# A change to a kernel

A Trainium2 kernel in raw Bass. Each change is traced through the code before it is run; then its result is given, and at the end why.

## The inputs

From the reference program:

~~~python
kernel_name = 'mk_recurrent_d1_jaxref_r4_5720d6'
~~~

The reference program's inputs, by name, type and shape:

~~~text
L0_attn_x: float32 [2, 2048, 256]
L0_attn_Ws: float32 [16, 256]
L0_attn_bs: float32 [16]
L0_attn_Wi: float32 [16, 256]
L0_attn_bi: float32 [16]
L0_attn_Wo: float32 [256, 16]
L0_attn_bo: float32 [256]
L0_attn_Wg: float32 [256, 256]
L0_attn_bg: float32 [256]
L0_attn_ln_w: float32 [256]
L0_attn_ln_b: float32 [256]
L0_attn_A: float32 [16, 16]
L0_ffn_input_ids: int32 [2, 128]
L0_ffn_gate_w: float32 [16, 256]
L0_ffn_gate_b: float32 [16]
L0_ffn_w13: float32 [16, 256, 256]
L0_ffn_w2: float32 [16, 256, 128]
L0_ffn_w13_s: float32 [256, 256]
L0_ffn_w2_s: float32 [256, 128]
~~~

## The kernel

This version passes the check below. Parts that the changes do not touch are left out, as marked.

~~~python
import concourse.bass as bass
from concourse import mybir
from contextlib import ExitStack
import numpy as np
class Counter:
    def __init__(self, handle, unit=1):
        self.handle, self.unit, self.value = handle, unit, 0
    def give(self):
        self.value += self.unit
        return self, self.value
class Queue:
    def __init__(self, counter):
        self.steps, self.counter = [], counter
    def do(self, make, *marks, counter=None, quiet=False):
        mark = None if quiet else (counter or self.counter).give()
        self.steps.append((make, marks, mark))
        return mark
    def emit(self, engine):
        reached = {}
        for make, marks, mark in self.steps:
            for sig, value in marks:
                if reached.get(sig.handle.name, 0) < value:
                    engine.wait_ge(sig.handle, value)
                    reached[sig.handle.name] = value
            instruction = make(engine)
            if mark is not None:
                instruction.then_inc(mark[0].handle, mark[0].unit)
def recurrent_gated_moe(nc: bass.Bass, x, w13t, w2t, router_wt, router_b, gate_wt, gate_b_row, state_wt, input_wt,
# ... lines 29 to 31 left out
    ALU, ACT, AX = mybir.AluOpType, mybir.ActivationFunctionType, mybir.AxisListType
    P = 128
    T, D = x.shape
    KD = D // P
    NT = T // P
    E = router_wt.shape[2]
    N = rec_at.shape[0]
    F = w2t.shape[0]
    TOPK = 4
    ROUTE_SCALE = 2.5
    EPS = 1e-5
    BT = 4
    NB = NT // BT
    BW = BT * P
    G = P // N
    L = 16
    C = BW // L
    SEQS = 2
    XS, WS = 16.0, 64.0
    DESCALE = 1.0 / (XS * WS)
    NBLK = T * TOPK // P + E
    NPAIR = NBLK // 2
    WG, W2 = KD * 2 * F, D
    WE = 2 * WG + 2 * W2
    STAGES = 4
    SPLIT3 = ((0, 0), (0, 1), (1, 0))
    ctx = ExitStack()
    with ctx:
        def sb(name, shape, dt=f32):
            return ctx.enter_context(nc.sbuf_tensor(name, shape, dt))
        def sem(name, unit=1):
            return Counter(ctx.enter_context(nc.semaphore(name)), unit)
        x_sb = sb("x_sb", [P, NT, D])
        mix_sb = sb("mix_sb", [P, NT, D])
        w_all = sb("w_all", [P, E, WE], f16)
        w_shared = sb("w_shared", [P, WE], f16)
        w_stage = sb("w_stage", [P, STAGES, WG + W2])
        xT = sb("xT", [P, 2, KD, T], f16)
        xn_f = sb("xn_f", [P, BT, D])
        xn_parts = sb("xn_parts", [P, 2, BT, 2, D], f16)
        zn_f = sb("zn_f", [P, BT, D])
        zn_parts = sb("zn_parts", [P, BT, 2, D], f16)
        zT = sb("zT", [P, 2, KD, BW], f16)
        mean_var = sb("mean_var", [P, NT, 2])
        var2 = sb("var2", [P, 2, NT])
        root2 = sb("root2", [P, 2, NT])
# ... lines 78 to 99 left out
        H = [sb(f"H{i}", [P, C, L]) for i in range(2)]
# ... lines 101 to 113 left out
        def scratch_of(width, pattern=None, dt=f32, rows=P, **dims):
            v = scratch[0:rows, at[0]:at[0] + width]
            at[0] += width
            assert at[0] <= NT * D
            v = v if dt is f32 else v.bitcast(dt)
            return v.rearrange(pattern, **dims) if pattern else v
        iota_4 = scratch_of(NBLK * TOPK // 2, "p (s k) -> p s k", dt=f16, k=TOPK)
        scores = scratch_of(NT * E, "p (n e) -> p n e", e=E)
        idx_h = scratch_of(NT * TOPK // 2, "p (n k) -> p n k", dt=f16, k=TOPK)
        chosen = scratch_of(TOPK * NT * E // 2, "p (n k e) -> p n k e", dt=f16, k=TOPK, e=E)
        chosen_any = scratch_of(NT * E // 2, "p (n e) -> p n e", dt=f16, e=E)
        chosen_2 = scratch_of(2 * BT * E, "p (n k e) -> p n k e", dt=f16, n=2 * BT, k=2)
        chosen_group = scratch_of(E // 2, dt=f16)
        chosen_before = scratch_of((NB // 2 + 1) * E // 2, "p (b e) -> p b e", dt=f16, e=E)
        slot_e = scratch_of(NT * E, "p (n e) -> p n e", e=E)
        slot_f = scratch_of(NT * TOPK, "p (n k) -> p n k", k=TOPK)
# ... lines 130 to 154 left out
        HOT_RING = 5
# ... lines 156 to 159 left out
        def stage_of(width, pattern=None, **dims):
            v = stages[:, used[0]:used[0] + width]
            used[0] += width
            assert used[0] <= STAGES * (WG + W2)
            return v.rearrange(pattern, **dims) if pattern else v
        gate_f = stage_of(KD * D, "p (k d) -> p k d", k=KD)
        state_f = stage_of(2 * KD * N, "p (i k n) -> p i k n", i=2, k=KD)
# ... lines 167 to 171 left out
        bias_part = stage_of(3 * D)[0:1].bitcast(bf16).rearrange("p (j b d) -> p j b d", j=3, b=2)
        sh_silu = xn_parts[:, 0, 0:2, :, :].rearrange("p b i d -> p (b i d)").bitcast(f32)
        sh_h = xn_parts[:, 0, 2:4, :, :].rearrange("p b i d -> p (b i d)").bitcast(f32)
        sh_parts = xn_parts[:, 1, 0:2, :, :].rearrange("p b i d -> p b (i d)")
        sh_y = xn_f[:, :, :].rearrange("p (s b) d -> p s b d", s=2)
        PW = 2 * 2 * D
        xg_T = xn_parts[:, 0, :, :, :].rearrange("p b i d -> p (b i d)").rearrange("p (s w) -> p s w", w=PW)
        silu_sb = xn_parts[:, 1, 0:2, :, :].rearrange("p b i d -> p (b i d)").bitcast(f32)\
            .rearrange("p (s b f) -> p s b f", s=2, b=2)
        h_sb = xn_parts[:, 1, 2:4, :, :].rearrange("p b i d -> p (b i d)").bitcast(f32)\
            .rearrange("p (s b f) -> p s b f", s=2, b=2)
        XG_RING, YS_RING = 8, 4
# ... lines 184 to 188 left out
        outw_p = xT_flat[:, o_at:o_at + 2 * G * D].rearrange("p (i g d) -> p i g d", i=2, g=G)
        outw_c = zn_f[:, 0, :].bitcast(f16).rearrange("p (i d) -> p i d", i=2)
        FIN_RING = 8
        fin_ring = w_all[:, :, :].rearrange("p e w -> p (e w)")[:, 0:FIN_RING * 2 * (TOPK + 1) * D].bitcast(f32)\
            .rearrange("p (r k d) -> p r k d", r=FIN_RING, k=TOPK + 1)
        bank = [ctx.enter_context(nc.psum_tensor(f"bank{i}", [P, 512], f32)) for i in range(8)]
        s_pe, s_act, s_dve, s_pool = sem("pe_done"), sem("act_done"), sem("dve_done"), sem("pool_done")
        pe, act, dve, pool, sync = Queue(s_pe), Queue(s_act), Queue(s_dve), Queue(s_pool), Queue(None)
        def load(dst, src, name, *marks, queue=None):
            return (queue or sync).do(lambda e: e.dma_start(dst, src), *marks, counter=sem(name, 16))
        XL = 4
        x_view = x.rearrange("(n p) d -> p n d", p=P)
        x_in = [load(x_sb[:, n:n + XL, :], x_view[:, n:n + XL, :], f"x_in{n}") for n in range(0, NT, XL)]
        router_in = load(router_f[:, :, :], router_wt, "router_in", queue=act)
        rb_in = load(router_bias[:, :], router_b.broadcast_to([P, E]), "rb_in", queue=act)
        lnw_in = load(lnw_sb[:, :], ln_w, "lnw_in", queue=act)
        lnb_in = load(lnb_sb[:, :], ln_b, "lnb_in", queue=act)
        sb_in = load(sbias[:, 0:1], state_b, "sb_in", queue=act)
        ib_in = load(sbias[:, 1:2], input_b, "ib_in", queue=act)
        def diagonal(t, fill_base, zeroed, width=P):
            return pool.do(lambda e: e.affine_select(out=t, in_=t, compare_op=ALU.not_equal, fill=1.0, base=fill_base,
                                                     pattern=[[-1, width]], channel_multiplier=1), zeroed)
# ... lines 211 to 226 left out
        ROW_SHIFT, ROW_BASE = 13, 127 << 10
        def iota(t, pattern, base, step):
            return pool.do(lambda e: e.iota(t, pattern=pattern, base=base, channel_multiplier=step,
                                            allow_small_or_imprecise_dtypes=True))
# ... lines 231 to 243 left out
        ORDER_E = (E, *range(E))
        def load_weights(n):
            e_idx, i = ORDER_E[n], n % STAGES
            staged[n] = (
                sync.do(lambda q: q.dma_start(stage[i][:, 0:WG], w13t[:, e_idx, :]), *stage_free[i], counter=s_w13[i]),
                sync.do(lambda q: q.dma_start(stage[i][:, WG:WG + W2], w2t[:, e_idx, :]), *stage_free[i], counter=s_w2[i]))
        def split_weights(n):
            e_idx, st = ORDER_E[n], stage[n % STAGES]
            dst = w_shared[:, :] if e_idx == E else w_all[:, e_idx, :]
            marks = []
            for hi, lo, src in ((dst[:, 0:WG], dst[:, WG:2 * WG], st[:, 0:WG]),
                                (dst[:, 2 * WG:2 * WG + W2], dst[:, 2 * WG + W2:WE], st[:, WG:WG + W2])):
                w = act.do(lambda q, src=src: q.activation(src, src, ACT.Copy, scale=WS), *staged[n])
                h = act.do(lambda q, hi=hi, src=src: q.activation(hi, src, ACT.Copy), w)
                marks.append(pool.do(lambda q, hi=hi, lo=lo, src=src: q.tensor_tensor(lo, src, hi, ALU.subtract), h))
            stage_free[n % STAGES], w_ready[e_idx] = (marks[1],), (h, marks[1])
            if n + STAGES <= E:
                load_weights(n + STAGES)
        for n in range(STAGES):
            load_weights(n)
        SB = NT // 4
        rstd_ready, stats_of = [], {}
        def norm_stats(q):
            r = slice(q * SB, (q + 1) * SB)
            for n in range(q * SB, (q + 1) * SB):
                st = dve.do(lambda e, n=n: e.bn_stats(stats[:, n, :], x_sb[:, n, :]), x_in[n // XL])
            for n in range(q * SB, (q + 1) * SB):
                mv = dve.do(lambda e, n=n: e.bn_aggr(mean_var[:, n, :], stats[:, n, :]), st)
            v = mean_var[:, r, 1]
            a = dve.do(lambda e: e.tensor_scalar(var2[:, 0, r], v, 1.0, EPS, ALU.mult, ALU.add), mv)
            b = dve.do(lambda e: e.tensor_scalar(var2[:, 1, r], v, 1.0 + EPS, EPS * EPS, ALU.mult, ALU.add), mv)
            stats_of[q] = act.do(lambda e: e.activation(root2[:, :, r], var2[:, :, r], ACT.Sqrt), a, b)
        def norm_scale(q):
            r = slice(q * SB, (q + 1) * SB)
            y = dve.do(lambda e: e.reciprocal(rstd2[:, :, r], root2[:, :, r]), stats_of[q])
            y = dve.do(lambda e: e.tensor_tensor(newton[:, :, r], rstd2[:, :, r], rstd2[:, :, r], ALU.mult), y)
            y = dve.do(lambda e: e.tensor_tensor(newton[:, :, r], newton[:, :, r], var2[:, :, r], ALU.mult), y)
            y = dve.do(lambda e: e.tensor_scalar(newton[:, :, r], newton[:, :, r], -0.5 * XS, 1.5 * XS, ALU.mult, ALU.add), y)
            rstd_ready.append(dve.do(lambda e: e.tensor_tensor(rstd2[:, :, r], rstd2[:, :, r], newton[:, :, r], ALU.mult), y))
        TP = [bank[0], bank[1]]
        tp = {"n": 0, "free": [(), ()]}
        def transposed(src_of, dst, ready, engine, *extra):
            s = tp["n"] % 2
            tb = TP[s][:, :].bitcast(f16)
            for j in range(2 * BT):
                t = pe.do(lambda e, j=j: e.transpose(tb[:, j * P:(j + 1) * P], src_of(j), ident_h[:, :]),
                          idh, *ready, *tp["free"][s], quiet=j < 2 * BT - 1)
            view = tb.rearrange("p (k t) -> p k t", k=KD) if len(dst.shape) == 3 else tb
            copy = (lambda e: e.activation(dst, view, ACT.Copy)) if engine is act else (lambda e: e.tensor_copy(dst, view))
            ev = engine.do(copy, t, *extra)
            tp["free"][s], tp["n"] = (ev,), tp["n"] + 1
            return t, ev
        ROUTE = [bank[2], bank[7]]
        parts_free, xf_free, xT_ready, xp_out, xn_made = [(), ()], [(), ()], {}, [], {}
        s_xp = [sem(f"x_parts_out{i}", 16) for i in range(2)]
        xp_view = x_parts_dram.rearrange("(n p) (i d) -> p n i d", p=P, i=2)
        def x_norm(b):
            ready, s = rstd_ready[b * BT // SB], b % 2
            xf = (xn_f, zn_f)[s]
            for i in range(BT):
                nx = dve.do(lambda e, n=b * BT + i, i=i: e.tensor_scalar(xf[:, i, :], x_sb[:, n, :], mean_var[:, n, 0:1],
                                                                         rstd2[:, 0, n:n + 1], ALU.subtract, ALU.mult),
                            ready, *xf_free[s])
            xh = act.do(lambda e: e.activation(xn_parts[:, s, :, 0, :], xf[:, :, :], ACT.Copy), nx, *parts_free[s])
            xl = pool.do(lambda e: e.tensor_tensor(xn_parts[:, s, :, 1, :], xf[:, :, :], xn_parts[:, s, :, 0, :],
                                                   ALU.subtract), xh, *parts_free[s])
            xf_free[s], xn_made[b] = (xl,), (xh, xl)
            xp_out.append(sync.do(lambda e: e.dma_start(xp_view[:, b * BT:(b + 1) * BT, :, :], xn_parts[:, s, :, :, :]), xl,
                                  counter=s_xp[s]))
        def x_transpose(b):
            s, made = b % 2, []
            for part in range(2):
                t, ev = transposed(lambda j, part=part: xn_parts[:, s, j % BT, part, (j // BT) * P:(j // BT + 1) * P],
                                   xT[:, part, :, b * BW:(b + 1) * BW], (xn_made[b][part],), dve if part else act)
                made.append(ev)
            parts_free[s] = (t, xp_out[b])
            xT_ready[b] = tuple(made)
        R, RANK = {"scored": {}}, bank[3]
        def route_batch(b):
            cols = slice(b * BT * E, (b + 1) * BT * E)
            order = [(pa, pw, k) for k in range(KD) for pa in range(2) for pw in range(2)]
            for n in range(b * BT, (b + 1) * BT):
                for j, (pa, pw, k) in enumerate(order):
                    rt = pe.do(lambda e, n=n, j=j, pa=pa, pw=pw, k=k:
                               e.matmul(ROUTE[b % 2][:, n * E:(n + 1) * E], xT[:, pa, k, n * P:(n + 1) * P],
                                        router_p[:, pw, k, :], start=j == 0, stop=j == len(order) - 1),
                               *xT_ready[b], r_lo, *R["scored"].get(b - 2, ()), quiet=j < len(order) - 1)
            R["sc"] = act.do(lambda e: e.activation(scores[:, :, :].rearrange("p n e -> p (n e)")[:, cols], ROUTE[b % 2][:, cols],
                                                    ACT.Sigmoid, scale=DESCALE), rt)
            R["scored"][b] = (R["sc"],)
        GT = 2 * BT
        NG = NT // GT
        def choose(g):
            r, first = slice(g * GT, (g + 1) * GT), g * GT
            bi = dve.do(lambda e: e.tensor_tensor(biased[:, r, :], scores[:, r, :],
                                                  router_bias[:, None, :].to_broadcast([P, GT, E]), ALU.add),
                        *R["scored"][2 * g + 1], rb_in)
            for n in range(first, first + GT):
                mx = dve.do(lambda e, n=n: e.max(top8[:, n, :], biased[:, n, :]), bi)
            for n in range(first, first + GT):
                ix = dve.do(lambda e, n=n: e.max_index(idx8[:, n, :], top8[:, n, :], biased[:, n, :]), mx)
            m = dve.do(lambda e: e.tensor_copy(idx_h[:, r, :], idx8[:, r, 0:TOPK]), ix)
            m = dve.do(lambda e: e.tensor_tensor(
                chosen[:, r, :, :].rearrange("p n k e -> p (n k) e"),
                idx_h[:, r, :].rearrange("p n k -> p (n k)")[:, :, None].to_broadcast([P, GT * TOPK, E]),
                iota_e[:, None, :].to_broadcast([P, GT * TOPK, E]), ALU.is_equal), m, iotas[1])
            def add(out_, a, c, *marks):
                return dve.do(lambda e: e.tensor_tensor(out_, a, c, ALU.add), *marks)
            m = add(chosen_2[:, :, :, :], chosen[:, r, 0:2, :], chosen[:, r, 2:4, :], m)
            any_ = add(chosen_any[:, r, :], chosen_2[:, :, 0, :], chosen_2[:, :, 1, :], m)
            m = add(chosen_2[:, 0:4, 0, :], chosen_any[:, first:first + 4, :], chosen_any[:, first + 4:first + 8, :], any_)
            m = add(chosen_2[:, 0:2, 1, :], chosen_2[:, 0:2, 0, :], chosen_2[:, 2:4, 0, :], m)
            m = add(chosen_group if g else chosen_before[:, 1, :], chosen_2[:, 0, 1, :], chosen_2[:, 1, 1, :], m)
            if g:
                m = add(chosen_before[:, g + 1, :], chosen_before[:, g, :], chosen_group, m)
            R["before", g + 1], R["any", g] = m, any_
        def rank(g):
            first = g * GT
            out_of = RANK[:, first * E:(first + GT) * E]
            pe.do(lambda e: e.matmul(out_of, before_h[:, :], chosen_any[:, first:first + GT, :].rearrange("p n e -> p (n e)"),
                                     start=True, stop=False), R["any", g], before_ready, quiet=True)
            if g:
                pe.do(lambda e: e.matmul(out_of.rearrange("p (t e) -> p t e", e=E), ones_h[:, :],
                                         chosen_before[:, g:g + 1, :].to_broadcast([P, GT, E]), start=False, stop=False),
                      R["before", g], ones_ready[2], quiet=True)
            for i in range(GT - 1):
                R["rank"] = pe.do(lambda e, i=i: e.matmul(
                    RANK[:, (first + i + 1) * E:(first + GT) * E].rearrange("p (t e) -> p t e", e=E), ones_h[:, :],
                    chosen_any[:, first + i:first + i + 1, :].to_broadcast([P, GT - 1 - i, E]), start=False,
                    stop=i == GT - 2), ones_ready[2], quiet=i < GT - 2)
        SG, SU, SY = bank[4], bank[5], [bank[0], bank[1]]
        shared = {"free": [(), ()], "up_free": (), "parts_read": (), "h": (), "y_free": [(), ()], "out": []}
        s_sy = [sem(f"shared_y_out{i}", 16) for i in range(2)]
        ysh_view = ys_dram.rearrange("(n p) d -> p n d", p=P)
        def shared_up(b):
            for half, bk in ((0, SG), (1, SU)):
                steps = [(k, px, pw) for k in range(KD) for px, pw in SPLIT3]
                for j, (k, px, pw) in enumerate(steps):
                    m = pe.do(lambda e, half=half, bk=bk, j=j, k=k, px=px, pw=pw:
                              e.matmul(bk[:, :], w_shared[:, pw * WG + (2 * k + half) * F:pw * WG + (2 * k + half + 1) * F],
                                       xT[:, px, k, b * BW:(b + 1) * BW], start=j == 0, stop=j == len(steps) - 1),
                              *w_ready[E], *xT_ready[b], *shared["up_free"], quiet=j < len(steps) - 1)
                if half == 0:
                    sg = act.do(lambda e: e.activation(sh_silu, SG[:, :], ACT.Silu, scale=DESCALE), m, *shared["up_free"], *xp_out[-2:])
            shared["up"] = (m, sg)
        def shared_hidden(b):
            m, sg = shared["up"]
            hf = dve.do(lambda e: e.scalar_tensor_tensor(out=sh_h, in0=SU[:, :], scalar=DESCALE, in1=sh_silu,
                                                         op0=ALU.mult, op1=ALU.mult), m, sg, *shared["h"])
            shared["up_free"] = (hf,)
            hh = act.do(lambda e: e.activation(sh_parts[:, 0, :], sh_h, ACT.Copy), hf, *shared["parts_read"])
            shared["h"] = (hh, pool.do(lambda e: e.tensor_tensor(sh_parts[:, 1, :], sh_h, sh_parts[:, 0, :], ALU.subtract),
                                       hh))
        def shared_down(b):
            for half, bk in enumerate(SY):
                for i2 in range(2):
                    i = half * 2 + i2
                    for j, (ph, pw) in enumerate(SPLIT3):
                        m = pe.do(lambda e, i=i, i2=i2, j=j, ph=ph, pw=pw, bk=bk:
                                  e.matmul(bk[:, i2 * D:(i2 + 1) * D], sh_parts[:, ph, i * P:(i + 1) * P],
                                           w_shared[:, 2 * WG + pw * W2:2 * WG + (pw + 1) * W2], start=j == 0,
                                           stop=j == 2), *shared["h"], *tp["free"][0], *tp["free"][1],
                                  *shared["free"][half], quiet=not (i2 == 1 and j == 2))
                ev = act.do(lambda e, half=half, bk=bk: e.activation(sh_y[:, half, :, :],
                                                                     bk[:, :].rearrange("p (b d) -> p b d", b=2),
                                                                     ACT.Copy, scale=1.0 / WS), m,
                            *shared["y_free"][half], *xf_free[0])
                o = sync.do(lambda e, half=half: e.dma_start(ysh_view[:, b * BT + half * 2:b * BT + half * 2 + 2, :],
                                                             sh_y[:, half, :, :]), ev, counter=s_sy[half])
                shared["y_free"][half] = (o,)
                shared["free"][half] = (ev,)
            shared["last"], shared["parts_read"] = m, (m,)
        norm_stats(0)
        entry_ready = dve.do(lambda e: e.tensor_scalar(entry[:, :, :].bitcast(i32), entry[:, :, :].bitcast(i32), ROW_SHIFT,
                                                       None, ALU.logical_shift_left), iotas[2])
        entry_ready = dve.do(lambda e: e.tensor_copy(entry_h[:, :, :], entry[:, :, :]), entry_ready)
        norm_stats(1)
        norm_scale(0)
        for b in range(NB + 3):
            if b < NB:
                x_norm(b)
            if b < 2:
                norm_stats(b + 2)
            if b < 3:
                norm_scale(b + 1)
            if 0 <= b - 1 < NB:
                x_transpose(b - 1)
            if 0 <= b - 2 < NB:
                route_batch(b - 2)
            if b < NB:
                split_weights(b)
            if b >= 5 and b % 2:
                rank((b - 5) // 2)
            if b == NB + 2:
                shared_up(0)
            if b >= 4 and b % 2 == 0:
                choose((b - 4) // 2)
        shared_hidden(0)
        rank(NG - 1)
        SMALL, TABLE = bank[6], bank[7]
        def route_blocks():
            c = pe.do(lambda e: e.matmul(SMALL[0:E, 0:1], chosen_before[:, NG, :], ones_h[:, 0:1], start=True, stop=True),
                      R["before", NG])
            m = dve.do(lambda e: e.tensor_scalar(count_i[0:E, 0:1], SMALL[0:E, 0:1], float(P - 1), None, ALU.add), c)
            m = dve.do(lambda e: e.tensor_scalar(count_i[0:E, 1:2], count_i[0:E, 0:1], 7, None,
                                                 ALU.arith_shift_right), m)
            m = dve.do(lambda e: e.tensor_copy(nblk_f[0:E, :], count_i[0:E, 1:2]), m)
            nb = dve.do(lambda e: e.tensor_copy(nblk_h[0:E, :], nblk_f[0:E, 0:1].to_broadcast([E, P])), m)
            pe.do(lambda e: e.matmul(SMALL[:, 32:32 + E], nblk_h[0:E, :], tri_h[:, 1, :], start=True, stop=True), nb,
                  tri_ready, quiet=True)
            be = pe.do(lambda e: e.matmul(SMALL[0:E, 64:65], tri_h[:, 0, :], nblk_h[0:E, 0:1], start=True, stop=True))
            bs = dve.do(lambda e: e.tensor_copy(blk_start[:, :], SMALL[:, 32:32 + E]), be)
            be = dve.do(lambda e: e.tensor_copy(blk_end[0:E, :], SMALL[0:E, 64:65]), be)
            R["slot_e"] = dve.do(lambda e: e.scalar_tensor_tensor(
                out=slot_e[:, :, :], in0=blk_start[:, None, :].to_broadcast([P, NT, E]), scalar=float(P),
                in1=RANK[:, :].rearrange("p (n e) -> p n e", e=E), op0=ALU.mult, op1=ALU.add), bs, R["rank"])
            d = dve.do(lambda e: e.tensor_scalar(ended[0:E, :], iota_blk[0:E, :], blk_end[0:E, 0:1], None, ALU.is_ge), be)
            R["eb"] = pe.do(lambda e: e.matmul(SMALL[0:1, 128:128 + NBLK], ones_col[0:E, :], ended[0:E, :], start=True,
                                               stop=True), d, ones_ready[0])
        def pick(dst, src, ready):
            m = dve.do(lambda e: e.tensor_tensor(picked[:, :, :, :], chosen[:, :, :, :],
                                                 src[:, :, None, :].to_broadcast([P, NT, TOPK, E]), ALU.mult), ready)
            return dve.do(lambda e: e.tensor_reduce(dst[:, :, :].rearrange("p n k -> p (n k)"),
                                                    picked[:, :, :, :].rearrange("p n k e -> p (n k) e"), AX.X, ALU.add), m)
        def route_slots():
            m = pick(slot_f, slot_e[:, :, :], R["slot_e"])
            m = dve.do(lambda e: e.tensor_copy(slot_i, slot_f[:, :, :].rearrange("p n k -> p (n k)")), m)
            a = dve.do(lambda e: e.tensor_scalar(part_i[:, 0, :], slot_i, P - 1, None, ALU.bitwise_and), m)
            b = dve.do(lambda e: e.tensor_scalar(part_i[:, 1, :], slot_i, 7, None, ALU.arith_shift_right), m)
            dve.do(lambda e: e.tensor_copy(slot_lo[:, :, :].rearrange("p n k -> p (n k)"), part_i[:, 0, :]), a)
            R["slots"] = dve.do(lambda e: e.tensor_copy(slot_hi[:, :, :].rearrange("p n k -> p (n k)"), part_i[:, 1, :]), b)
        hot_free = [()] * HOT_RING
        def table_tile(n):
            r = n % HOT_RING
            def each(src, width):
                return src[:, n, None, :].to_broadcast([P, width, TOPK])
            hi = dve.do(lambda e: e.tensor_tensor(hi_hot[:, r, :, :], iota_4[:, :, :], each(slot_hi, NBLK), ALU.is_equal),
                        R["slots"], iotas[0], *hot_free[r])
            lo = dve.do(lambda e: e.tensor_tensor(lo_hot[:, r, :, :], iota_4[:, 0:P, :], each(slot_lo, P), ALU.is_equal),
                        R["slots"], *hot_free[r])
            R["hot", n] = (hi, lo)
        def table_product(n):
            r, (hi, lo) = n % HOT_RING, R["hot", n]
            lo = dve.do(lambda e: e.tensor_tensor(lo_hot[:, r, :, :], lo_hot[:, r, :, :],
                                                  entry_h[:, n, None, :].to_broadcast([P, P, TOPK]), ALU.mult), lo,
                        entry_ready)
            for k in range(TOPK):
                m = pe.do(lambda e, k=k: e.matmul(TABLE[:, 0:NBLK], lo_hot[:, r, :, k], hi_hot[:, r, :, k],
                                                  start=n == 0 and k == 0, stop=n == NT - 1 and k == TOPK - 1),
                          hi, lo, quiet=k < TOPK - 1)
            hot_free[r] = (m,)
            R["table"] = m
# ... lines 496 to 509 left out
        def pick_weights(i):
            q = NT // 4
            r = slice(i * q, (i + 1) * q)
            m = dve.do(lambda e: e.tensor_tensor(picked[:, r, :, :], chosen[:, r, :, :],
                                                 scores[:, r, None, :].to_broadcast([P, q, TOPK, E]), ALU.mult), R["table"])
            R["topk_w"] = dve.do(lambda e: e.tensor_reduce(topk_w[:, r, :].rearrange("p n k -> p (n k)"),
                                                           picked[:, r, :, :].rearrange("p n k e -> p (n k) e"), AX.X,
                                                           ALU.add), m)
        def route_weights():
            m = R["topk_w"]
            m = dve.do(lambda e: e.tensor_reduce(norm[:, :], topk_w[:, :, :], AX.X, ALU.add), m)
            m = dve.do(lambda e: e.reciprocal(norm[:, :], norm[:, :]), m)
            m = dve.do(lambda e: e.tensor_tensor(topk_w[:, :, :], topk_w[:, :, :],
                                                 norm[:, :, None].to_broadcast([P, NT, TOPK]), ALU.mult), m)
            R["weights"] = dve.do(lambda e: e.tensor_scalar(topk_w[:, :, :], topk_w[:, :, :], ROUTE_SCALE / WS, None,
                                                            ALU.mult), m)
        MID = P - N
        def load_small():
            free = tuple(m for marks in stage_free for m in marks)
            gate_in = load(gate_f, gate_wt, "gate_in", *free)
            state_in = load(state_f[:, 0, :, :], state_wt, "state_in", *free)
            input_in = load(state_f[:, 1, :, :], input_wt, "input_in", *free)
            gb_in = load(bias_in[:, 0, :], gate_b_row, "gb_in", *free)
            ob_in = load(bias_in[:, 1, :], out_b_row, "ob_in", *free)
            R["small"] = (gate_in, state_in, input_in, gb_in, ob_in)
# ... lines 535 to 547 left out
        def state_bias_sum():
            srep = R["state_rep"]
            for k in range(KD):
                mm = pe.do(lambda e, k=k: e.matmul(SMALL[:, 0:1], state_rep[:, k, :, :].rearrange("p g n -> p (g n)"),
                                                   lnb_sb[:, k:k + 1], start=k == 0, stop=k == KD - 1), srep, lnb_in, R["experts"])
            b = dve.do(lambda e: e.tensor_tensor(state_bias[:, :], sbias[:, 0:1], sbias[:, 1:2], ALU.add), sb_in, ib_in)
            R["state_bias"] = dve.do(lambda e: e.tensor_tensor(state_bias[:, :], state_bias[:, :], SMALL[:, 0:1], ALU.add),
                                     b, mm)
# ... lines 556 to 574 left out
        def gate_weights():
            mm = R["gate_bias_product"]
            for k in range(KD):
                gw = dve.do(lambda e, k=k: e.tensor_scalar(gate_f[:, k, :], gate_f[:, k, :], lnw_sb[:, k:k + 1], WS,
                                                           ALU.mult, ALU.mult), mm, lnw_in)
            hi = dve.do(lambda e: e.tensor_copy(gate_p[:, 0, :, :], gate_f[:, :, :]), gw)
            R["gate_w"] = dve.do(lambda e: e.tensor_tensor(gate_p[:, 1, :, :], gate_f[:, :, :], gate_p[:, 0, :, :],
                                                           ALU.subtract), hi)
        U, GATE = bank[6], bank[7]
        Z = {"f": xf_free[1], "parts": (), "T": (), "gate": ()}
        gate_ready = {}
        def z_norm(b):
            ready = rstd_ready[b * BT // SB]
            for i in range(BT):
                Z["zn"] = dve.do(lambda e, n=b * BT + i, i=i: e.tensor_scalar(
                    zn_f[:, i, :], x_sb[:, n, :], mean_var[:, n, 0:1], rstd2[:, 1, n:n + 1], ALU.subtract, ALU.mult),
                    ready, *Z["f"])
        def z_hi(b):
            Z["hi"] = act.do(lambda e: e.activation(zn_parts[:, :, 0, :], zn_f[:, :, :], ACT.Copy), Z["zn"], *Z["parts"])
        def z_lo(b):
            lo = dve.do(lambda e: e.tensor_tensor(zn_parts[:, :, 1, :], zn_f[:, :, :], zn_parts[:, :, 0, :],
                                                  ALU.subtract), Z["hi"], *Z["parts"])
            Z["f"], Z["made"] = (lo,), (Z["hi"], lo)
        def z_transpose(b, part):
            t, ev = transposed(lambda j: zn_parts[:, j % BT, part, (j // BT) * P:(j // BT + 1) * P], zT[:, part, :, :],
                               (Z["made"][part],), act if part == 0 else dve, *Z["T"])
            Z["parts"] = (t,)
            Z.setdefault("ev", []).append(ev)
        def z_input(b):
            ready, Z["ev"] = tuple(Z["ev"][-2:]), []
            Z["ready"] = ready
            steps = [(k, pz, pw) for k in range(KD) for pz, pw in SPLIT3]
            for j, (k, pz, pw) in enumerate(steps):
                R["u"] = pe.do(lambda e, j=j, k=k, pz=pz, pw=pw:
                               e.matmul(U[:, :], state_pad[:, pw, k, MID - b * N:MID - b * N + P], zT[:, pz, k, :],
                                        start=b == 0 and j == 0, stop=b == NB - 1 and j == len(steps) - 1),
                               *ready, R["state_w"], R["state_bias"], quiet=j < len(steps) - 1)
        def z_gate(b, half):
            for i2 in range(2):
# ... lines 614 to 620 left out
                gm = pe.do(lambda e, i2=i2: e.matmul(GATE[:, i2 * D:(i2 + 1) * D], ones_row3[:, :], bias_rows[:, 0, :],
                                                     start=False, stop=True), R["bias_rows"], ones_ready[1])
            n = b * BT + half * 2
            gs = act.do(lambda e: e.activation(mix_sb[:, n:n + 2, :].rearrange("p n d -> p (n d)"), GATE[:, :],
                                               ACT.Tanh, scale=0.5 * DESCALE), gm, R["weights"])
            Z["gate"], Z["T"] = (gs,), (gm,)
            gate_ready[n] = gate_ready[n + 1] = gs
        def u_done():
            R["u_sb"] = act.do(lambda e: e.activation(u_sb[:, :, :].rearrange("p c j -> p (c j)"), U[:, :], ACT.Identity,
                                                      bias=state_bias[:, 0:1], scale=DESCALE), R["u"], R["state_bias"])
        SP = [bank[6], bank[7]]
        scan = {"tanh": None, "n": 0, "start": None, "free": None}
        def scan_step(p, j):
            if scan["free"] is None:
                scan["free"] = [(R["u_sb"],), Z["gate"]]
            n = scan["n"]
            sp, first = SP[n % 2], p == 0 and j == 0
            a = pe.do(lambda e: e.matmul(sp[:, 0:C], ident_f[:, :], u_sb[:, :, j], start=True, stop=first), idf,
                      R["u_sb"], *scan["free"][n % 2])
            if not first:
                h = H[p][:, :, j - 1] if j else start[p - 1][:, :]
                a = pe.do(lambda e: e.matmul(sp[:, 0:C], rec_bd[:, :], h, start=False, stop=True), rec_in,
                          scan["tanh"] if j else scan["start"])
            t = act.do(lambda e: e.activation(H[p][:, :, j], sp[:, 0:C], ACT.Tanh), a)
            scan["tanh"], scan["n"], scan["free"][n % 2] = t, n + 1, (t,)
        def scan_shift(p):
            n = scan["n"]
            sp = SP[n % 2]
            m = pe.do(lambda e: e.matmul(sp[:, 0:1], shift_f[:, :], H[p][:, C - 1:C, L - 1], start=True, stop=True),
                      shift_ready, scan["tanh"], *scan["free"][n % 2])
            dve.do(lambda e: e.tensor_copy(start[p][:, 1:C], H[p][:, 0:C - 1, L - 1]), scan["tanh"])
            b = dve.do(lambda e: e.tensor_copy(start[p][:, 0:1], sp[:, 0:1]), m)
            scan["n"], scan["start"], scan["free"][n % 2] = n + 1, b, (b,)
        def scan_check():
            n = scan["n"]
            sp = SP[n % 2]
            d = dve.do(lambda e: e.tensor_tensor(differ[:, :], start[0][:, :], start[1][:, :], ALU.not_equal), scan["start"])
            d = dve.do(lambda e: e.tensor_reduce(differ_max[:, :], differ[:, :], AX.X, ALU.add), d)
            m = pe.do(lambda e: e.matmul(sp[0:1, 0:1], differ_max[:, :], ones_col[:, :], start=True, stop=True), d,
                      ones_ready[0], *scan["free"][n % 2])
            R["flag"] = dve.do(lambda e: e.tensor_copy(flag[:, :], sp[0:1, 0:1]), m)
        GU, HT, YP = [bank[2], bank[3]], bank[4], bank[5]
        s_xg = [sem(f"x_gathered{i}", 16) for i in range(XG_RING)]
        s_ys = [sem(f"y_scattered{i}", 16) for i in range(YS_RING)]
        M = {"gathered": {}, "xg_read": {}, "xT": {}, "gu": {}, "gu_free": {}, "h": {}, "ht_free": (), "yp_free": (),
             "scattered": {}, "down": {}, "ys": {}, "hf": {}, "htc": {}, "hT": {}}
        expert_value = {}
        def gather(n):
            free = (M["xg_read"][n - XG_RING],) if n >= XG_RING else (shared["last"], *xp_out)
            for j in range(2):
                M["gathered"][n] = pool.do(lambda e, j=j: e.indirect_dma_start(
                    out=x_ring[:, n % XG_RING, j, :], out_offset=None, in_=x_parts_dram,
                    in_offset=bass.IndirectOffsetOnAxis(ap=token_of[:, 2 * n + j:2 * n + j + 1], axis=0)),
                    R["tokens"], *free, counter=s_xg[n % XG_RING])
        def scatter(n):
            for j in range(2):
                M["scattered"][n] = pool.do(lambda e, j=j: e.indirect_dma_start(
                    out=y_dram, out_offset=bass.IndirectOffsetOnAxis(ap=row_of[:, 2 * n + j:2 * n + j + 1], axis=0),
                    in_=y_ring[:, n % YS_RING, j, :], in_offset=None), R["rows"], M["ys"][n],
                    counter=s_ys[n % YS_RING])
        VL = 8
        def load_experts(b0):
            def make(e):
                loads, values = nc.values_load_multi_w_load_instructions(
                    expert_of[0:1, b0:b0 + VL], engines=[e.engine], min_val=0, max_val=E - 1,
                    skip_runtime_bounds_check_because="a count of at most E experts, clamped to E - 1 on the chip")
                for i, v in enumerate(values):
                    expert_value[b0 + i] = v
                return loads[-1]
            pe.do(make, R["experts"], quiet=True)
        def pair_x(n):
            s = n % 2
            free = (M["gu"][n - 2],) if n >= 2 else (shared["last"],)
            t, M["xT"][n] = transposed(lambda j: x_ring[:, n % XG_RING, j // 4, (j % 4) * P:(j % 4 + 1) * P],
                                       xg_T[:, s, :], (M["gathered"][n],), dve, *free)
            M["xg_read"][n] = t
        def pair_up(n):
# ... lines 698 to 710 left out
            gv = gu[:, :].rearrange("p (b f) -> p b f", b=2)
            sg = act.do(lambda e: e.activation(silu_sb[:, n % 2, :, :], gv[:, :, 0:F], ACT.Silu, scale=DESCALE),
                        M["gu"][n], *M["hf"].get(n - 2, ()))
            hf = dve.do(lambda e: e.scalar_tensor_tensor(out=h_sb[:, n % 2, :, :], in0=gv[:, :, F:2 * F], scalar=DESCALE,
# ... lines 715 to 717 left out
        def pair_split(n):
            hf, = M["gu_free"][n]
            hh = act.do(lambda e: e.activation(h_parts[:, n % 2, :, 0, :], h_sb[:, n % 2, :, :], ACT.Copy), hf,
                        *M["htc"].get(n - 2, ()))
            hl = dve.do(lambda e: e.tensor_tensor(h_parts[:, n % 2, :, 1, :], h_sb[:, n % 2, :, :],
                                                  h_parts[:, n % 2, :, 0, :], ALU.subtract), hh)
            M["h"][n], M["hf"][n] = (hh, hl), (hl,)
        def pair_h(n):
            tb = HT[:, :].bitcast(f16)
            for q in range(4):
                t = pe.do(lambda e, q=q: e.transpose(tb[:, q * P:(q + 1) * P], h_parts[:, n % 2, q // 2, q % 2, :],
                                                     ident_h[:, :]), *M["h"][n], *M["ht_free"], quiet=q < 3)
            M["htc"][n] = (t,)
            c = dve.do(lambda e: e.tensor_copy(hT_sb[:, n % 2, :, :, :].rearrange("p b i f -> p (b i f)"), tb[:, 0:4 * P]),
                       t, *((M["down"][n - 2],) if n >= 2 else ()))
            M["ht_free"], M["hT"][n] = (c,), c
        def pair_down(n):
            for j in range(2):
                for i, (ph, pw) in enumerate(SPLIT3):
                    m = pe.do(lambda e, b=2 * n + j, j=j, i=i, ph=ph, pw=pw: e.matmul(
                        YP[:, j * D:(j + 1) * D], hT_sb[:, n % 2, j, ph, :],
                        w_all[:, bass.ds(expert_value[b], 1), 2 * WG + pw * W2:2 * WG + (pw + 1) * W2],
                        start=i == 0, stop=i == 2), M["hT"][n], *M["yp_free"], quiet=not (i == 2 and j == 1))
            M["down"][n] = m
            r = n % YS_RING
            free = (M["scattered"][n - YS_RING],) if n >= YS_RING else ()
            y = act.do(lambda e: e.activation(y_ring[:, r, :, :].rearrange("p b d -> p (b d)"), YP[:, :], ACT.Copy),
                       m, *free)
            M["yp_free"], M["ys"][n] = (y,), y
        fb = {k: ctx.enter_context(nc.semaphore(f"fb_{k}")) for k in ("sum", "state", "next", "copied", "end_act", "end_dve")}
        def differs(eng):
            flag_ready = R["flag"]
            eng.wait_ge(flag_ready[0].handle, flag_ready[1])
            return eng.value_load(flag[0:1, 0:1], min_val=0, max_val=P * C)
        def take(eng, s):
            eng.wait_ge(s, 1)
            eng.sem_inc(s, -1)
        PASSES = T // SEQS // L - 1
        def fallback_pe(eng):
            v = differs(eng)
            with eng.If(v != 0):
                with eng.Fori(0, PASSES):
                    for j in range(L):
                        eng.matmul(SP[0][:, 0:C], ident_f[:, :], u_sb[:, :, j], start=True, stop=False)
                        h = H[1][:, :, j - 1] if j else start[1][:, :]
                        eng.matmul(SP[0][:, 0:C], rec_bd[:, :], h, start=False, stop=True).then_inc(fb["sum"], 1)
                        take(eng, fb["state"])
# ... lines 765 to 769 left out
        def fallback_act(eng):
            v = differs(eng)
            with eng.If(v != 0):
                with eng.Fori(0, PASSES):
                    for j in range(L):
                        take(eng, fb["sum"])
                        eng.activation(H[1][:, :, j], SP[0][:, 0:C], ACT.Tanh).then_inc(fb["state"], 1)
                take(eng, fb["end_act"])
        def fallback_dve(eng):
            v = differs(eng)
            with eng.If(v != 0):
                with eng.Fori(0, PASSES):
                    take(eng, fb["next"])
                    eng.tensor_copy(start[1][:, 1:C], H[1][:, 0:C - 1, L - 1])
                    eng.tensor_copy(start[1][:, 0:1], SP[1][:, 0:1]).then_inc(fb["copied"], 1)
                take(eng, fb["end_dve"])
        def general_recurrence():
            for q, steps in ((pe, fallback_pe), (act, fallback_act), (dve, fallback_dve)):
                q.do(steps, quiet=True)
        O = {"free": [(), ()]}
        Hv = [H_p[:, i, :, :].rearrange("p c j -> p (c j)") for i in range(2)]
        def out_weights():
            outw_in = sync.do(lambda e: e.dma_start(zn_f[:, 1, :], out_wt), *Z["f"], counter=sem("outw_in", 16))
            zero = pool.do(lambda e: e.memset(outw_p[:, :, :, :], 0.0), shared["last"])
            hi = dve.do(lambda e: e.tensor_scalar(outw_c[:, 0, :], zn_f[:, 1, :], WS, None, ALU.mult), outw_in)
            lo = dve.do(lambda e: e.scalar_tensor_tensor(out=outw_c[:, 1, :], in0=zn_f[:, 1, :], scalar=WS,
                                                         in1=outw_c[:, 0, :], op0=ALU.mult, op1=ALU.subtract), hi)
            s_ow = sem("outw_placed", 16)
            for g in range(G):
                O["w"] = sync.do(lambda e, g=g: e.dma_start(outw_p[g * N:(g + 1) * N, :, g, :],
                                                            outw_c[g * N:(g + 1) * N, :, :]), lo, zero, counter=s_ow)
        def state_parts():
            hh = act.do(lambda e: e.activation(H_p[:, 0, :, :], H[1][:, :, :], ACT.Copy, scale=XS), R["flag"])
            O["h"] = (hh, dve.do(lambda e: e.scalar_tensor_tensor(out=H_p[:, 1, :, :], in0=H[1][:, :, :], scalar=XS,
                                                                  in1=H_p[:, 0, :, :], op0=ALU.mult, op1=ALU.subtract), hh))
        def out_mix(n):
            ob, g, i = SP[n % 2], n // BT, n % BT
            for j, (ph, pw) in enumerate(SPLIT3):
                pe.do(lambda e, j=j, ph=ph, pw=pw, ob=ob, g=g, i=i:
                      e.matmul(ob[:, 0:D], Hv[ph][:, i * P:(i + 1) * P], outw_p[:, pw, g, :], start=j == 0, stop=False),
                      *O["h"], O["w"], *O["free"][n % 2], quiet=True)
            om = pe.do(lambda e, ob=ob: e.matmul(ob[:, 0:D], ones_row3[:, :], bias_rows[:, 1, :], start=False, stop=True),
                       R["bias_rows"])
            q = dve.do(lambda e: e.tensor_scalar(xn_f[:, n % BT, :], x_sb[:, n, :], mean_var[:, n, 0:1],
                                                 rstd2[:, 0, n:n + 1], ALU.subtract, ALU.mult),
                       *shared["y_free"][0], *shared["y_free"][1], *O.get(("q", n - BT), ()))
            a = dve.do(lambda e: e.scalar_tensor_tensor(out=mix_sb[:, n, :], in0=mix_sb[:, n, :], scalar=1.0,
                                                        in1=ob[:, 0:D], op0=ALU.add, op1=ALU.mult), om, gate_ready[n])
            O["free"][n % 2] = (a,)
            O["mix", n] = dve.do(lambda e: e.scalar_tensor_tensor(
                out=mix_sb[:, n, :], in0=mix_sb[:, n, :], scalar=0.5 * DESCALE * XS, in1=xn_f[:, n % BT, :], op0=ALU.mult,
                op1=ALU.add), a, q)
            O["q", n] = (O["mix", n],)
        route_blocks()
        shared_down(0)
        shared_up(1)
        route_slots()
        shared_hidden(1)
        shared_down(1)
        ahead = 2
        for n in range(NT):
            table_tile(n)
            if n:
                table_product(n - 1)
            b = ahead + n // 5
            if n % 5 == 0 and b < NB:
                shared_up(b)
            if n % 5 == 3 and b < NB:
                shared_hidden(b)
            if n % 5 == 1 and ahead < b <= NB:
                shared_down(b - 1)
            if n % 3 == 0 and NB + n // 3 <= E:
                split_weights(NB + n // 3)
        table_product(NT - 1)
        finish_table()
        all_w = w_ready[E - 1]
        gu_first = (R["sc"], R["slot_e"])
        M["yp_free"], M["ht_free"] = shared["up_free"], shared["up_free"]
        tp["free"] = list(shared["free"])
        SLOTS = 3
        load_small()
        side = [None, (pick_weights, 0), None, (pick_weights, 1), None, (pick_weights, 2), None, (pick_weights, 3), None,
                (state_weights,), None, (state_bias_sum,), (z_norm, 0), None, (z_hi, 0), (bias_weights,), None,
                (z_lo, 0), (route_weights,), None, (gate_weights,), None, (z_transpose, 0, 0), (z_transpose, 0, 1), None]
        for b in range(NB):
            more = b + 1 < NB
            side += [(z_input, b), (z_norm, b + 1) if more else None, (z_gate, b, 0), (z_hi, b + 1) if more else None,
                     (z_gate, b, 1), (z_lo, b + 1) if more else None, None]
            side += [(z_transpose, b + 1, 0), (z_transpose, b + 1, 1), None] if more else []
        side += [(u_done,), None]
        for p in range(2):
            side += [(scan_step, p, j) for j in range(L)] + [(scan_shift, p)]
        side += [(out_weights,), (scan_check,), None, None, None, (general_recurrence,), (state_parts,), None, None]
        room = SLOTS * NPAIR - len(side)
        assert room >= NT
        for n in range(NT):
            side += [(out_mix, n)] + [None] * (room * (n + 1) // NT - room * n // NT - 1)
        def beside(slot):
            if slot < len(side) and side[slot] is not None:
                step, *args = side[slot]
                step(*args)
        AHEAD = XG_RING - 2
        for n in range(AHEAD):
            gather(n)
        pair_x(0)
        pair_x(1)
        pair_up(0)
        pair_split(0)
        for n in range(NPAIR + 1):
            if n + AHEAD < NPAIR:
                gather(n + AHEAD)
            if n >= 2:
                scatter(n - 2)
            if n + 2 < NPAIR:
                pair_x(n + 2)
            beside(SLOTS * n)
            if n + 1 < NPAIR:
                pair_up(n + 1)
                pair_split(n + 1)
            beside(SLOTS * n + 1)
            if n < NPAIR:
                pair_h(n)
            beside(SLOTS * n + 2)
            if n >= 1:
                pair_down(n - 1)
        scatter(NPAIR - 1)
        all_scattered = [M["scattered"][n] for n in range(NPAIR - YS_RING, NPAIR)]
        s_yin = [sem(f"y_in{i}", 16) for i in range(FIN_RING)]
        y_view = y_dram[0:T * TOPK, :].rearrange("(n p k) d -> p n k d", p=P, k=TOPK)
        s_out = [sem(f"out_stored{i}", 16) for i in range(FIN_RING)]
        o_view = out.rearrange("(n p) d -> p n d", p=P)
        last_pe = M["down"][NPAIR - 1]
        stored, y_in, finished = {}, {}, []
        def load_results(n):
            r = n % FIN_RING
            free = (stored[n - FIN_RING],) if n >= FIN_RING else (last_pe,)
            sync.do(lambda e: e.dma_start(fin_ring[:, r, TOPK, :], ysh_view[:, n, :]),
                    *shared["y_free"][0], *shared["y_free"][1], *free, counter=s_yin[r])
            y_in[n] = sync.do(lambda e: e.dma_start(fin_ring[:, r, 0:TOPK, :], y_view[:, n, :, :]), *all_scattered,
                              counter=s_yin[r])
        def result(n):
            r = n % FIN_RING
            acc, c = fin_ring[:, r, TOPK, :], y_in[n]
            for k in range(TOPK):
                c = dve.do(lambda e, k=k: e.scalar_tensor_tensor(
                    out=acc, in0=fin_ring[:, r, k, :], scalar=topk_w[:, n, k:k + 1], in1=acc, op0=ALU.mult, op1=ALU.add),
                    c, R["weights"])
            sg = act.do(lambda e: e.activation(acc, acc, ACT.Silu), c)
            m = pool.do(lambda e: e.tensor_tensor(acc, acc, mix_sb[:, n, :], ALU.mult), sg, O["mix", n])
            finished.append((n, acc, m))
        def store(n, acc, m):
            m = dve.do(lambda e: e.scalar_tensor_tensor(out=acc, in0=acc, scalar=1.0 / XS, in1=x_sb[:, n, :], op0=ALU.mult,
                                                        op1=ALU.add), m)
            stored[n] = act.do(lambda e: e.dma_start(o_view[:, n, :], acc), m, counter=s_out[n % FIN_RING])
        LOADS = FIN_RING - 3
        for n in range(LOADS):
# ... lines 926 to 938 left out
        def _(eng):
            pe.emit(eng)
        @block.scalar
        def _(eng):
            act.emit(eng)
        @block.vector
        def _(eng):
            dve.emit(eng)
        @block.gpsimd
        def _(eng):
            pool.emit(eng)
        @block.sync
        def _(eng):
            sync.emit(eng)
def kernel(**inputs):
# ... lines 954 to 956 left out
    P = 128
    B, S, D = a["L0_attn_x"].shape
    def on_partitions(w):
        return w.reshape(w.shape[0], D // P, P).transpose(2, 1, 0)
# ... lines 961 to 964 left out
    arrays = {
# ... lines 966 to 974 left out
        "state_b": np.tile(a["L0_attn_bs"], P // n)[:, None],
        "input_b": np.tile(a["L0_attn_bi"], P // n)[:, None],
        "rec_at": a["L0_attn_A"].T,
        "out_wt": np.tile(a["L0_attn_Wo"].T, (P // n, 1)),
# ... lines 979 to 984 left out
    args = [nc.dram_tensor(k, v.shape, mybir.dt.from_np(v.dtype), kind="ExternalInput").ap() for k, v in arrays.items()]
    out = nc.dram_tensor("out", (B * S, D), mybir.dt.float32, kind="ExternalOutput").ap()
    tokens, topk = B * S, 4
    x_parts = nc.dram_tensor("x_parts", (tokens, 2 * D), mybir.dt.float16, kind="Internal").ap()
    routed_y = nc.dram_tensor("routed_y", (tokens * topk + (tokens * topk // P + a["L0_ffn_gate_w"].shape[0]) * P, D), mybir.dt.float32, kind="Internal").ap()
    shared_y = nc.dram_tensor("shared_y", (tokens, D), mybir.dt.float32, kind="Internal").ap()
# ... lines 991 to 994 left out
~~~

## The check

Each version is built for the chip and then run in the instruction-level simulator with its race detector on. The run must end, and the outputs must be finite and agree with the reference within bounds. A version can fail by a data race, a semaphore race, a deadlock, NaN or inf, wrong values, a read of memory that it has not written, or a refusal by the build. The simulator fills memory that was never written with NaN and refuses most reads of bytes that still belong to an earlier tile.

## Change 1, to the kernel above

~~~diff
--- before.py
+++ after.py
@@ -419,25 +419,25 @@
         entry_ready = dve.do(lambda e: e.tensor_copy(entry_h[:, :, :], entry[:, :, :]), entry_ready)
         norm_stats(1)
         norm_scale(0)
-        for b in range(NB + 3):
+        for b in range(NB + 4):
             if b < NB:
                 x_norm(b)
             if b < 2:
                 norm_stats(b + 2)
             if b < 3:
                 norm_scale(b + 1)
-            if 0 <= b - 1 < NB:
-                x_transpose(b - 1)
             if 0 <= b - 2 < NB:
-                route_batch(b - 2)
+                x_transpose(b - 2)
+            if 0 <= b - 3 < NB:
+                route_batch(b - 3)
             if b < NB:
                 split_weights(b)
+            if b >= 6 and b % 2 == 0:
+                rank((b - 6) // 2)
+            if b == NB + 3:
+                shared_up(0)
             if b >= 5 and b % 2:
-                rank((b - 5) // 2)
-            if b == NB + 2:
-                shared_up(0)
-            if b >= 4 and b % 2 == 0:
-                choose((b - 4) // 2)
+                choose((b - 5) // 2)
         shared_hidden(0)
         rank(NG - 1)
         SMALL, TABLE = bank[6], bank[7]
@@ -855,7 +855,7 @@
             more = b + 1 < NB
             side += [(z_input, b), (z_norm, b + 1) if more else None, (z_gate, b, 0), (z_hi, b + 1) if more else None,
                      (z_gate, b, 1), (z_lo, b + 1) if more else None, None]
-            side += [(z_transpose, b + 1, 0), (z_transpose, b + 1, 1), None] if more else []
+            side += [(z_transpose, b + 1, 0), None, (z_transpose, b + 1, 1), None] if more else []
         side += [(u_done,), None]
         for p in range(2):
             side += [(scan_step, p, j) for j in range(L)] + [(scan_shift, p)]
~~~

### Trace

1. The diff, hunk by hunk.
 - Loop bound: `range(NB + 3)` becomes `range(NB + 4)`, one more trip.
 - `x_transpose(b - 1)` becomes `x_transpose(b - 2)`. It touches `xn_parts[:, s]`, banks 0 and 1, `xT`, and the Python record `parts_free[s]`.
 - `route_batch(b - 2)` becomes `route_batch(b - 3)`. It touches banks 2 and 7 and `scores`.
 - `rank` moves to even b >= 6, `shared_up(0)` to b == NB+3, and `choose` to odd b >= 5. They touch bank 3, the `chosen*` buffers, and banks 4 and 5.
 - Side list: one `None` goes between the two `z_transpose` entries of each later batch. It touches slot counts, with `zn_parts`, `zT` and the shared banks 0 and 1 as data.

2. Sizes. `RANK` holds NT*E columns of one 512-column bank. With NT = 32 and E = 16 it is exactly full, which gives T = 4096, NB = 8, NG = 4, NBLK = 128+16 = 144 and NPAIR = 72. NT and E are inferred from this fit; no later finding depends on their exact values beyond NB being at least 3.

3. Does `choose` still find its inputs?
 - `choose(g)` runs at b = 5+2g and needs `R["scored"][2g+1]`, which `route_batch` makes at trip 2g+4.
 - First: `choose(0)` at b=5, `scored[1]` at trip 4. Last: `choose(3)` at b=11, `scored[7]` at trip 10.
 - The range ends at b=11, so every key exists.

4. Does `rank` follow `choose`?
 - Even b = 6, 8, 10 gives `rank(0)`, `rank(1)`, `rank(2)`. `choose(0)`, `choose(1)`, `choose(2)` ran at 5, 7, 9.
 - `rank(NG - 1)` after the loop follows `choose(3)` at 11.
 - `R["any", g]` is set in each case, and `R["before", g]` for every g above 0, where `rank` reads it. This closes.

5. `shared_up(0)` at b=11 reads `xT` of batch 0 and `w_ready[E]`, both made much earlier. `sh_silu` lies on `xn_parts[:, 0, 0:2]`, whose last `x_parts` stores are in `*xp_out[-2:]`. Its matmul m follows every transpose on the PE queue, and matmuls complete in program order. This closes.

6. `route_batch` guards its bank with `*R["scored"].get(b - 2, ())`. The function's own index is still in step: trip 5 routes batch 2 and finds `scored[0]`, set at trip 3. This closes.

7. What does `x_norm` wait for before it overwrites `xn_parts[:, s]`?
 - The writer is `xh = act.do(... activation(xn_parts[:, s, :, 0, :] ...), nx, *parts_free[s])`, with `s = b % 2`. `xl` on the pool engine uses the same marks.
 - `parts_free[s] = (t, xp_out[b])` is set only inside `x_transpose(b)`.
 - Marks are expanded when `do` is called, so the value at trace time is what counts.
 - Before the change, trip 2 began with `x_norm(2)` after trip 1 had run `x_transpose(0)`, so `parts_free[0]` held the transpose and store of batch 0.

8. The changed loop by hand.
 - Trip 0: `x_norm(0)`, s=0, `parts_free[0] = ()`. It writes `xn_parts[:, 0]` and queues the store `xp_out[0]`.
 - Trip 1: `x_norm(1)`, s=1. No transpose runs, since b-2 = -1.
 - Trip 2: `x_norm(2)`, s=0. `parts_free[0]` is still `()`. Only afterwards does the trip run `x_transpose(0)`, which sets it.
 - Thus `xh` of batch 2 overwrites `xn_parts[:, 0, :, 0, :]` waiting only for `nx`.

9. Does some other chain order it?
 - `nx` of batch 2 waits for `rstd_ready[1]` and `*xf_free[0]`, which is `xl` of batch 0, a pool subtraction.
 - The store `xp_out[0]` also waits for that `xl`. So the store of batch 0 and the activation of batch 2 are siblings behind one mark, and neither waits for the other.
 - The transposes of batch 0 wait for `idh`, `xn_made[0][part]` and the bank's free mark. None of the three names `xh` of batch 2, and `xh` names no PE mark.
 - Earlier entries on the ScalarE queue at trip 2 are the opening loads, square roots, `xh` of batches 0 and 1, and weight splits. None waits for a PE transpose, because no transpose exists yet in any queue. Earlier VectorE entries are the same in that respect.
 - So PE reads `xn_parts[:, 0, ...]` while ScalarE and the pool engine write it, unordered, and the DMA reads it too. The Trainium skill's overview page says the engines run in parallel and synchronize only through semaphores.

10. Middle and last trips.
 - Trip 4: `x_norm(4)` finds `parts_free[0] = (t of batch 0, xp_out[0])`, one generation stale. Transposes and store of batch 2 are unguarded.
 - Trip 7: `x_norm(7)` holds batch 3's marks while batch 5 is being read. The fault repeats for every b >= 2.

11. What about the counter `s_xp[0]`? At trip 4 the wait is for value 16 while the store of batch 2 may already be in flight on the same semaphore. The Trainium skill's DMA page warns that with two transfers sharing a semaphore, a later one's early completions can fill an earlier one's count. This is a second fault, later in the program than step 8.

12. Could it hang instead? Transposes of batch 0 wait only for work already ahead in the ScalarE and pool queues. Every mark passed to `do` points to an earlier-traced step, so no cycle forms among them.

13. The side list.
 - Old length: 25 opening entries, 8*7 + 7*3 = 77, then 2, 34 and 9, in all 147. The new one has 7 more, 154.
 - `room` = 216 - 154 = 62 against NT = 32, so `assert room >= NT` holds.
 - `Z["ev"][-2:]` still takes both evictions, and the shared banks 0 and 1 keep their marks through `tp["free"]` if a `pair_x` falls between. `Z["parts"] = (t,)` from part 1 covers part 0, since PE completes in order.

14. Weighing. The earliest fault is the overwrite of `xn_parts[:, 0]` by batch 2 against batch 0's PE transposes and store, with no ordering mark on any schedule. A real overwrite would also spoil values, and the `s_xp` ambiguity follows at trip 4, but both come after the unordered access. The forecast is a data race.

Verdict before the run: it fails with a data race (chance of passing: 2 in 100).

### Result

The version failed with a data race.

~~~text
RaceCondition: Single-core race (core 0)
WRITE(xn_parts) without proper synchronization with prior op READ(xn_parts) which is PE instruction #1, but this WRITE is only synchronized with PE instructions through #0.
Prior Instruction I-54 :  PE Matmult wait:S[act_done]>=3 out=[dt.float16@bank0_set:[[1024, 128], [1, 128]]] in=[dt.float16@ident_h_set:[[128, 128], [1, 128]], dt.float16@xn_parts_set:[[4096, 128], [1, 128]]] start_tensor_calc=True stop_tensor_calc=True is_transpose=True tile_size=(128, 128) tile_position=(0, 0) 
Current Instruction I-9730 : ACT Activation wait:S[dve_done]>=103 out=[dt.float16@xn_parts_set:[[4096, 128], [512, 4], [1, 256]]] in=[dt.float32@xn_f_set:[[1024, 128], [1, 1024]], 0, 1, 0] func=ActivationFunctionType.Copy  update:S[act_done]++1
  Fi
~~~

## Trying a fix

Steps 8 and 9 found this fault. PE Matmult I-54, PE instruction #1, is a batch 0 transpose reading xn_parts; ACT Activation I-9730 is the overwriting xh, waiting only for dve_done>=103. The text is cut after "Fi". A repair must record x_transpose(b - 2) marks before x_norm(b).

~~~diff
--- before.py
+++ after.py
@@ -421,4 +421,6 @@
         norm_scale(0)
         for b in range(NB + 4):
+            if 0 <= b - 2 < NB:
+                x_transpose(b - 2)
             if b < NB:
                 x_norm(b)
@@ -427,6 +429,4 @@
             if b < 3:
                 norm_scale(b + 1)
-            if 0 <= b - 2 < NB:
-                x_transpose(b - 2)
             if 0 <= b - 3 < NB:
                 route_batch(b - 3)
~~~

From trip 2 on, x_norm(b) finds the transpose and store of batch b - 2 in parts_free[s], so both writers of xn_parts wait for them, and each s_xp counter has one store in flight. The two-trip lag stays. The evictions now precede xh on their queues, but wait only for earlier-traced work, so no cycle is seen. The remaining risk is the shifted side list beside left-out pair code. Chance of passing: 91 in 100.

The patched version passed the check.

The run bears out that moving the call closes the race; the patched version was not run on a chip. The run does not separate the recorded transpose mark from queue order: the VectorE eviction of batch b - 2 waits for its transposes and now stands ahead of `x_norm(b)`. The store of batch b - 2 is ordered by its mark alone. The patch cures the fault and keeps the two-trip lag by trip number. The order of `x_norm(b - 1)`, `x_transpose(b - 2)` and `x_norm(b)` is again that of the kernel before change 1; the transpose stays later in that it now follows `split_weights(b - 1)`. Against change 1 the patch gives up a possible overlap from trip 2 on: `x_norm(b)` queues on VectorE behind the eviction of batch b - 2, as it did before change 1. A third `xn_parts` slot would be another place to mend, its space unchecked, so the "must" of the try is too strong. The side-list hunk was not tested alone.

## Why change 1 failed

Marks bind at trace time: `*parts_free[s]` is expanded when `do` is called, and only `x_transpose` assigns it. That rule is in the code. Before the change, `x_transpose(b - 2)` ran on trip b - 1, so the record was filled before `x_norm(b)`; under change 1 it ran on trip b, after `x_norm(b)` had expanded the record. The skill's overview page says engines synchronize only through semaphores and calls unsynced access a real hazard, so a chip would be exposed too (not run).

The trace in hindsight. The forecast was right. Step 8 decided it, with step 9 closing the other chains. One sentence of the trace is too wide: step 2 says that no later finding depends on the exact values of NT and E beyond NB being at least 3, yet the last trips in steps 3 to 5 and the slot counts and assert in step 13 use them. The race in steps 7 to 9 does not need them. The second fault, step 11's shared `s_xp[0]`, was not reported, so the failing run leaves it open. In the patched version it is gone: `x_norm(2)` waits for `xp_out[0]` before the next store on that semaphore is issued, and `x_norm(4)` waits for `xp_out[2]`, leaving one store in flight per semaphore. Step 2's NT and E were inferred from a fit; step 13's 147, 154 and 62 rest on them and recount correctly. Its side-list edit also stands in the patched version.

To carry over. When a software pipeline's consumer is moved one trip later, check for each double-buffered slot whether the Python record of its free marks already holds the marks of the slot's latest readers when the next writer's `do` call expands it, since an older generation's marks are no guard either; a depth of two with a lag of two leaves the order within the trip decisive.
